# A change to a kernel

A Trainium2 kernel in Tile. Each change is traced through the code before it is run; then its result is given, and at the end why.

## The inputs

The reference program's inputs, by name, type and shape:

~~~text
L0_attn_x: float32 [8, 512, 512]
L0_attn_w_attn: float32 [512, 1536]
L0_attn_b_attn: float32 [1536]
L0_attn_w_proj: float32 [512, 512]
L0_attn_b_proj: float32 [512]
L0_ffn_w_fc: float32 [2048, 512]
L0_ffn_w_proj: float32 [512, 2048]
~~~

## The kernel

This version passes the check below. Parts that the changes do not touch are left out, as marked.

~~~python
from contextlib import ExitStack
import concourse.bass as bass
import concourse.tile as tile
from concourse import mybir
from concourse.bass import ts
from concourse.masks import make_causal_mask, make_identity
from concourse._compat import with_exitstack
F32 = mybir.dt.float32
F32R = mybir.dt.float32r
F16 = mybir.dt.float16
BF16 = mybir.dt.bfloat16
I32 = mybir.dt.int32
AF = mybir.ActivationFunctionType
# ... lines 14 to 20 stand in the diff
THETA = 10000.0
EPS_LN = 1e-5
# ... lines 23 to 32 stand in the diff
    tc: tile.TileContext,
    x: bass.AP,
    w_attn: bass.AP,
    b_cols: bass.AP,
    w_proj: bass.AP,
    b_proj: bass.AP,
    w_fcT: bass.AP,
    w_outT: bass.AP,
    rope: bass.AP,
    rope_cols: bass.AP,
    out: bass.AP,
):
    nc = tc.nc
    B, T, E = x.shape
    FF = w_fcT.shape[1]
    NT = T // P
    NE = E // P
    NF = FF // P
# ... lines 51 to 62 stand in the diff
    small = ctx.enter_context(tc.tile_pool(name="small", bufs=3))
    ps_sc = ctx.enter_context(tc.tile_pool(name="ps_sc", bufs=2, space=PSUM))
    ps_mm = ctx.enter_context(tc.tile_pool(name="ps_mm", bufs=4, space=PSUM))
    def row_tile():
        return rowp.tile([P, 512], F32, tag="row", name="row")
    def mm_tile():
        return ps_mm.tile([P, 512], F32, tag="mm", name="mm")
    def sc_tile():
        return ps_sc.tile([P, 2, 512], F32, tag="sc", name="sc")
    def tiny(n=1, name="tiny"):
        return small.tile([P, n], F32, tag=f"{name}{n}", name=name)
    def f(ap):
        return ap.bitcast(F32)
    ident = const.tile([P, P], F32)
    make_identity(nc, ident)
    ident_r = const.tile([P, P], F32R)
    nc.vector.tensor_copy(ident_r, ident)
    ident_b = const.tile([P, P], BF16)
    make_identity(nc, ident_b)
    mask_b = const.tile([P, P], BF16)
    make_causal_mask(nc, mask_b, mask_val=MASKED)
    ones = const.tile([P, P], F32)
    nc.gpsimd.memset(ones, 1.0)
    mhalf = const.tile([P, 1], F32)
# ... lines 87 to 94 stand in the diff
        mv = tiny(2, "mv")
        for j, r in enumerate(rows):
# ... lines 97 to 110 stand in the diff
    cs = x1p.tile([P, 2, E // 2], F32, tag="x1", name="cs")
    def qk_biases():
        n = 2 * NE
        t = tiny(n, "bt")
        nc.vector.tensor_tensor(bqk, bcol[:, 0:n], rcol[:, 0:n], ALU.mult)
        nc.vector.tensor_tensor(t, bcol[:, n : 2 * n], rcol[:, n : 2 * n], ALU.mult)
        nc.vector.tensor_tensor(bqk, bqk, t, ALU.add)
    def rotate(dst, w, c, s, eng):
        wv = w.rearrange("p s (f two) -> p s f two", two=2)
        dv = dst.rearrange("p s (f two) -> p s f two", two=2)
        a, bb = wv[:, :, :, 0], wv[:, :, :, 1]
        shape = [P, w.shape[1], w.shape[2] // 2]
        c, s = (t[:, None, :].to_broadcast(shape) for t in (c, s))
        for n, (x1, x2, op) in enumerate(((c, s, ALU.subtract), (s, c, ALU.add))):
            t = pp.tile([P, 2, *shape[1:]], F32, tag="p", name="rope")
# ... lines 126 to 145 stand in the diff
        rot = x1p.tile([P, NE, P], F32, tag="x1", name="rot")
# ... lines 147 to 176 stand in the diff
            nc.tensor.matmul(
                vi[:, k : k + 1], ex[0:1, ts(k, P)], ones[0:1, 0:1], start=True, stop=True
            )
        nc.vector.tensor_copy(vinv, vi[:, :NE])
# ... lines 181 to 202 stand in the diff
        nc.sync.dma_start(out=bp_bc, in_=b_proj.partition_broadcast(P))
        add = mm_tile()
        for k in range(NE):
            bv = pp.tile([P, P], F32, tag="p", name="bv")
            nc.vector.tensor_scalar(
                bv, ones, bcol[:, 4 * NE + k : 4 * NE + k + 1], None, ALU.mult
            )
            nc.tensor.matmul(add, bv, raw[:, k, :], start=(k == 0), stop=(k == NE - 1))
# ... lines 211 to 218 stand in the diff
    def pieces(n):
        src = (w_fcT, w_outT)[n].rearrange("(c p) f -> p c f", p=P)
        dst = (wfc, wout)[n]
        for i in range(NF):
            c, f0 = divmod(i * 512, src.shape[2])
            t = tp.tile([P, 512], F32, tag=f"qT8{i % 2}", name="tw")
            nc.sync.dma_start(out=t, in_=src[:, c, f0 : f0 + 512])
            yield i, t, dst[:, c, f0 : f0 + 512]
    tsums = [const.tile([P, NF], F32, tag=f"tsum{n}", name="tsum") for n in range(2)]
    def magnitudes(n):
        for i, t, _ in pieces(n):
            nc.scalar.activation(t, t, AF.Abs, accum_out=tsums[n][:, i : i + 1])
            yield
    def thresholds(n):
        rows = const.tile([P, 1], F32, tag=f"tps{n}", name="tps")
        nc.vector.tensor_reduce(rows, tsums[n], AX.X, ALU.add)
        tot = mm_tile()
        nc.tensor.matmul(tot[:, 0:1], ones, rows, start=True, stop=True)
        inv_n = 1.0 / (E * FF)
        half = const.tile([P, 1], F32, tag=f"thalf{n}", name="thalf")
        nhalf = const.tile([P, 1], F32, tag=f"tnhalf{n}", name="tnhalf")
        gq = const.tile([P, 1], F32, tag=f"tgq{n}", name="tgq")
        nc.vector.tensor_scalar(half, tot[:, 0:1], inv_n, EPS_BIT, ALU.mult, ALU.add)
        nc.vector.tensor_scalar(half, half, 0.5, None, ALU.mult)
        nc.vector.tensor_scalar(nhalf, half, -1.0, None, ALU.mult)
        nc.vector.tensor_scalar(gq, tot[:, 0:1], inv_n, 1.0 / Q_S, ALU.mult, ALU.mult)
        gqs[n], thr[n] = gq, (half, nhalf)
    def ternarize(n):
        for i, t, d in pieces(n):
            half, nhalf = thr[n]
            neg = tp.tile([P, 512], BF16, tag=f"q{i % 2}", name="neg")
            nc.vector.tensor_scalar(neg, t, nhalf, None, ALU.is_lt)
            nc.vector.scalar_tensor_tensor(d, t, half, neg, ALU.is_gt, ALU.subtract)
# ... lines 252 to 291 stand in the diff
                n = 0
                for hw, hx in PASSES:
# ... lines 294 to 301 stand in the diff
                        n += 1
                        if n == 6:
# ... lines 304 to 324 stand in the diff
                        yield
            bias = bqk[:, s * NG + g : s * NG + g + 1]
            hi, lo = (src[:, 1, :], src[:, 0, :]) if s == 0 else (src[:, 2, :], src[:, 3, :])
            nc.scalar.activation(hi, ps, AF.Identity, bias=bias)
            nc.vector.scalar_tensor_tensor(lo, ps, bias, f(hi), ALU.add, ALU.subtract)
            yield
    def stack(u):
        st, src = stacks[u % NST], srcs.pop(u)
        for j in range(2):
            rows = slice((u % 2 * 2 + j) * HD, (u % 2 * 2 + j + 1) * HD)
            for n, sl in enumerate((slice(1, 3), slice(1, 4, 2), slice(0, 3, 2))):
                nc.sync.dma_start(out=f(st[ts(n, HD), j, :, :]), in_=f(src[rows, sl, :]))
        yield
    def maxima(u):
        st, nmx = stacks[u % NST], nmxs[u % 2]
        nm = small.tile([P, NT, 2], F32, tag="nmax", name="nmax")
        for i in range(NT):
            n = (i + 1) * P
            sc = sc_tile()
            for j in range(2):
                nc.tensor.matmul(
                    sc[:, j, : max(n, 256)],
                    st[0:KR, j, 0, ts(i, P)],
                    st[0:KR, j, 1, : max(n, 256)],
                    start=True,
                    stop=False,
                )
# ... lines 352 to 377 stand in the diff
        def key_block(dst, j, c, q0):
            nc.tensor.matmul(
                dst, st[:, j, 1, ts(c, P)], st[:, j, 0, q0 * P :], start=True, stop=False
            )
        for j in range(2):
            ps = sc_tile()
            for c in range(2):
                key_block(ps[:, c, : T - c * P], j, c, c)
                nc.tensor.matmul(ps[:, c, :P], mask_b, ident_b, start=False, stop=True)
            flat = ps.rearrange("p c q -> p (c q)")
            halves.append(exps(flat[:, : 7 * P], [7 * P]))
            yield
        ps = sc_tile()
        for j in range(2):
            key_block(ps[:, j, : 2 * P], j, 3, 2)
            nc.tensor.matmul(ps[:, j, P : 2 * P], mask_b, ident_b, start=False, stop=True)
            key_block(ps[:, j, 2 * P :], j, 2, 2)
            nc.tensor.matmul(ps[:, j, 2 * P : 3 * P], mask_b, ident_b, start=False, stop=True)
        halves.append(exps(ps[:, :, P:], [2, 3 * P]))
        yield
    def weighted(u):
        b, p = divmod(u, NPAIR)
        halves = probs.pop(u)
        if p % 2 == 0:
            ons[b, p // 2] = act1.tile([P, NT, P], F32, tag="on", name="on")
        on = ons[b, p // 2]
        vt = vts[p // 4 * NT : (p // 4 + 1) * NT]
        for j in range(2):
            h = (2 * p + j) % 8
            o = ps_mm.tile([P, NT, 2 * HD + 1], F32, tag="mm", name="o")
            for i in range(NT):
                blocks = []
                for c in range(i + 1):
                    for half in range(2):
                        if c < 2:
                            t = halves[j][half]
                            at = i * P if c == 0 else (3 + i) * P
                        else:
                            t = halves[2][half][:, j, :]
                            at = 0 if c == 3 else (i - 1) * P
                        blocks.append((t[:, at : at + P], vt[c][:, h, :]))
                for n, (pt, v) in enumerate(blocks):
                    nc.tensor.matmul(
                        o[:, i, :], pt, v, start=(n == 0), stop=(n == len(blocks) - 1)
                    )
            rs = tiny(NT, "rs")
            nc.vector.reciprocal(rs, o[:, :, 2 * HD])
            os_ = small.tile([P, NT, HD], F32, tag="os", name="os", bufs=2)
            nc.vector.tensor_reduce(
                os_,
                o[:, :, : 2 * HD].rearrange("p i (a d) -> p i d a", a=2),
                AX.X,
                ALU.add,
            )
# ... lines 432 to 438 stand in the diff
            )
# ... lines 440 to 450 stand in the diff
        nc.gpsimd.tensor_scalar(nm, mv[:, 0:1], -1.0, None, ALU.mult)
        if scale is None:
            inv_sqrt(r, mv[:, 1:2], EPS_LN)
        else:
            nc.gpsimd.tensor_scalar(r, mv[:, 1:2], scale, scale, ALU.mult, ALU.mult)
            inv_sqrt(r, r, EPS_LN)
            nc.gpsimd.tensor_scalar(r, r, scale, None, ALU.mult)
        return nm, r
# ... lines 459 to 470 stand in the diff
                n += 1
# ... lines 472 to 478 stand in the diff
        nc.sync.dma_start(out=x1, in_=x[b, ts(i, P), :])
        nc.gpsimd.tensor_tensor(x1, x1, y, ALU.add)
        x1s[b, i] = x1
        yield
    def scale_of(top):
        s = tiny(name="qs")
        nc.vector.reciprocal(s, top)
        nc.vector.tensor_scalar(s, s, Q_S, None, ALU.mult)
        return s
    def quantised_T(rows, s, q=None, qT=None):
        n = rows.shape[1] // P
        if q is None:
            q = [tp.tile([P, n * P], F16, tag=f"q{h}", name="q") for h in range(2)]
        if qT is None:
            qT = [
                tp.tile([P, n, P], F16, tag=f"qT{n}{h}", name="qT", bufs=1 if n == NE else 2)
                for h in range(2)
            ]
        nc.vector.tensor_scalar(rows, rows, s, Q_S, ALU.mult, ALU.min)
        nc.scalar.copy(q[0], rows)
        nc.vector.scalar_tensor_tensor(q[1], rows, -Q_S, q[0], ALU.max, ALU.subtract)
        for h in range(2):
            nc.sync.dma_start_transpose(out=qT[h], in_=q[h])
        return qT
    ff = {}
    def ff_front(b, c, spare=False):
        x1 = x1s[b, c]
        mv = stats(x1)
        nm = tiny(name="nm")
        nc.vector.tensor_scalar(nm, mv[:, 0:1], -1.0, None, ALU.mult)
        xs = row_tile()
        nc.gpsimd.tensor_scalar(xs, x1, nm, 1.0, ALU.add, ALU.mult)
        top = tiny(name="top")
        nc.vector.tensor_reduce(top, xs, AX.X, ALU.max, apply_absolute_value=True)
        r1, v2, sc = tiny(name="r1"), tiny(name="v2"), tiny(name="fsc")
        inv_sqrt(r1, mv[:, 1:2], EPS_LN)
        nc.gpsimd.tensor_scalar(v2, mv[:, 1:2], r1, r1, ALU.mult, ALU.mult)
        inv_sqrt(v2, v2, EPS_BIT)
        nc.gpsimd.tensor_scalar(sc, top, r1, v2, ALU.mult, ALU.mult)
        nc.gpsimd.tensor_scalar(sc, sc, gqs[0], None, ALU.mult)
        qT = None
        if spare:
            t = act1.tile([P, 2, NE, P], F16, tag="on", name="qT")
            qT = [t[:, half] for half in range(2)]
        ff[b, c] = [quantised_T(xs, scale_of(top), qT=qT), sc]
        yield
    def ff_expand(b, c, spare=False):
# ... lines 526 to 536 stand in the diff
        pss = []
        for o2 in range(2):
            ps = sc_tile()
            pss.append(ps)
            for o1 in range(2):
                o = 2 * o2 + o1
                for n in range(2 * NE):
                    nc.tensor.matmul(
                        ps[:, o1, :],
                        xsT[n // NE][:, n % NE, :],
                        wfc[:, n % NE, ts(o, 512)],
                        start=(n == 0),
                        stop=(n == 2 * NE - 1),
                    )
            nc.scalar.activation(
                h[:, ts(o2, 1024)],
                ps.rearrange("p a f -> p (a f)"),
                AF.Gelu,
                scale=sc,
                accum_out=hsum[:, o2 : o2 + 1],
            )
            yield
        nm = tiny(name="hnm")
        nc.vector.tensor_scalar(nm, hsum[:, 0:1], hsum[:, 1:2], -1.0 / FF, ALU.add, ALU.mult)
        hsq, htop = tiny(2, "hsq"), tiny(2, "htop")
        for o2 in range(2):
            hh = h[:, ts(o2, 1024)]
            nc.gpsimd.tensor_scalar(hh, hh, nm, 1.0, ALU.add, ALU.mult)
            nc.vector.tensor_reduce(
                htop[:, o2 : o2 + 1], hh, AX.X, ALU.max, apply_absolute_value=True
            )
        for o2 in range(2):
            junk = tp.tile([P, 1024], BF16, tag="q0", name="junk")
            nc.scalar.activation(
                junk, h[:, ts(o2, 1024)], AF.Square, accum_out=hsq[:, o2 : o2 + 1]
            )
        top = tiny(name="htop")
        nc.vector.tensor_reduce(top, htop, AX.X, ALU.max)
        s = scale_of(top)
        r, sc = tiny(name="hr"), tiny(name="hsc")
        nc.gpsimd.tensor_scalar(r, hsq[:, 0:1], hsq[:, 1:2], 1.0 / FF, ALU.add, ALU.mult)
        inv_sqrt(r, r, EPS_BIT)
        nc.gpsimd.tensor_scalar(sc, top, r, gqs[1], ALU.mult, ALU.mult)
        yield
        hTs = []
        for o2 in range(2):
            hTs.append(quantised_T(h[:, ts(o2, 1024)], s, q[o2], qT[o2]))
            yield
        ff[b, c] = [hTs, sc]
    def ff_contract(b, c):
        hTs, sc = ff.pop((b, c))
        ps = mm_tile()
        n = 0
        for o2, hT in enumerate(hTs):
            for half in range(2):
                for k in range(NF // 2):
                    nc.tensor.matmul(
                        ps,
                        hT[half][:, k, :],
                        wout[:, o2 * NF // 2 + k, :],
                        start=(n == 0),
                        stop=(n == 2 * NF - 1),
                    )
                    n += 1
                    if n % 4 == 0:
                        yield
        nm, r = norm_coeffs(stats(ps), sc)
        y = row_tile()
        nc.vector.tensor_scalar(y, ps, nm, r, ALU.add, ALU.mult)
        nc.gpsimd.tensor_tensor(y, y, x1s.pop((b, c)), ALU.add)
        nc.sync.dma_start(out=out[b, ts(c, P), :], in_=y)
        yield
    def step(gen):
        return next(gen, None)
    def run(*gens):
        for gen in gens:
            for _ in gen:
                pass
    def weave(main, fill):
        n = 0
        for k, m in enumerate(main):
            step(m)
            while n * len(main) < (k + 1) * len(fill):
                step(fill[n])
                n += 1
    xTs, srcs, probs, ons, oTs, x1s = {}, {}, {}, {}, {}, {}
    NU = B * NPAIR
    idle = iter(())
    def body():
        nc.sync.dma_start(
            out=cs.rearrange("p a f -> p (a f)"),
            in_=rope.rearrange("a f -> (a f)").partition_broadcast(P),
        )
        X1 = prepare_x(0)
        run_some(X1, 2)
        make_qk_weights(0, 0)
        make_qk_weights(1, 0)
        nc.sync.dma_start(out=bcol, in_=b_cols)
        nc.sync.dma_start(out=rcol, in_=rope_cols)
        qk_biases()
        run(X1)
        fill_constants()
        make_qk_weights(0, 1)
        QK = queries_keys(0, 0)
        run_some(QK, 4)
        make_qk_weights(1, 1)
        run(QK, stack(0), stack(1), queries_keys(0, 1))
        M, S = idle, maxima(0)
        run_some(S, NT)
        make_v_weights()
        run(values(0, 0))
        T = [ternarize(0), ternarize(1)]
        for u in range(NU):
            b, p = divmod(u, NPAIR)
            M, S = S, maxima(u + 1) if u + 1 < NU else idle
            A = probabilities(u)
            W = weighted(u - 1) if u else idle
            G = gather(*divmod((u - 3) // 2, NG)) if p % 2 and u > 2 else idle
            if u + 2 < NU:
                run(stack(u + 2))
            fill = []
            if p in (1, 3):
                fill += [queries_keys(b, (p + 3) // 2)] * 8
            if p == 4:
                fill += [values(b, 1)] * 8
            if b + 1 < B:
                if p in (5, 7):
                    fill += [queries_keys(b + 1, (p - 5) // 2)] * 8
                if p == 3:
                    X1 = prepare_x(b + 1)
                if p == 4:
                    fill += [X1] * 4
                if p == 6:
                    fill += [values(b + 1, 0)] * 8
            P0 = idle
            if b:
                if p == 1:
                    P0 = project(b - 1, 0)
                if p == 2:
                    for i in range(1, NT):
                        fill += [project(b - 1, i)] * 2
            fb, n = divmod(u - NPAIR - 2, NPAIR)
            X = ff_expand(fb, n // 2) if fb >= 0 and n % 2 == 0 else idle
            C = ff_contract(fb, n // 2) if fb >= 0 and n % 2 else idle
            run_some(M, 1)
            if p:
                run_some(X, 2)
            if fb >= 0 and n % 2 and n < NPAIR - 1:
                run(ff_front(fb, n // 2 + 1))
            if p == 0:
                weave([X, S, X, S, S, A, W, S, A, W, A], fill)
            else:
                weave([S, S, G, S, S, P0, P0, A, W, A, W, A], fill)
            run(P0)
            if p == 1 and b:
                run(ff_front(b - 1, 0))
            if p == 3 and b + 1 < B:
                run_some(X1, 2)
            weave([C] * 8, [])
            run(X, C)
            run(*fill)
            if u < 2:
                run(magnitudes(u))
            if u in (0, 2):
                make_qk_weights(0, u // 2 + 2)
                make_qk_weights(1, u // 2 + 2)
            if u == 3:
                make_proj_weights()
                thresholds(0)
                thresholds(1)
            if 4 <= u < 8:
                run_some(T[(u - 4) // 2], 8)
        tail()
    def run_some(gen, n):
        for _ in range(n):
            step(gen)
    def tail():
        b = B - 1
        X = ff_expand(b - 1, 3)
        W = weighted(NU - 1)
        run(ff_front(b - 1, 3)) if (b - 1, 3) not in ff else None
        weave([X, W, X, W], [])
        run(X)
        run(gather(b, NG - 1), project(b, 0), ff_front(b, 0), project(b, 1), ff_front(b, 1, True))
        run(ff_contract(b - 1, 3), project(b, 2), project(b, 3))
        Xs = [ff_expand(b, c, c % 2 == 1) for c in range(NT)]
# ... lines 723 to 735 left out
):
# ... lines 737 to 739 left out
    freqs = np.float32(THETA) ** -(np.arange(0, HD, 2, dtype=np.float32) / np.float32(HD))
# ... lines 741 to 744 left out
    rope_cols = np.concatenate(
        [np.tile(t.reshape(-1, P).T, (1, 2)) for t in per_column], axis=1
    )
    cols = np.asarray(L0_attn_b_attn).reshape(-1, P).T
    n_qk = cols.shape[1] // 3 * 2
    swapped = cols[:, :n_qk].reshape(P // 2, 2, n_qk)[:, ::-1].reshape(P, n_qk)
    b_cols = np.concatenate([cols[:, :n_qk], swapped, cols[:, n_qk:]], axis=1)
    given = {
# ... lines 753 to 757 left out
        "w_fcT": np.asarray(L0_ffn_w_fc).T,
        "w_outT": np.asarray(L0_ffn_w_proj).T,
# ... lines 760 to 764 left out
    for name, a in given.items():
        a = np.ascontiguousarray(a)
        arrays[f"in_{name}"] = a
        args.append(
            nc.dram_tensor(
                f"in_{name}", a.shape, mybir.dt.from_np(a.dtype), kind="ExternalInput"
            ).ap()
        )
    args.append(nc.dram_tensor("out", given["x"].shape, F32, kind="ExternalOutput").ap())
# ... lines 774 to 777 left out
~~~

## The check

Each version is built for the chip and then run in the instruction-level simulator with its race detector on. The run must end, and the outputs must be finite and agree with the reference within bounds. A version can fail by a data race, a semaphore race, a deadlock, NaN or inf, wrong values, a read of memory that it has not written, or a refusal by the build. The simulator fills memory that was never written with NaN and refuses most reads of bytes that still belong to an earlier tile. Tile gives a tile its slot at its first write; tiles of one tag take their slots in the order in which the code first writes them, while other ready work may be reordered; a deadlock over slots is found when the kernel is built. The race detector takes semaphore waits and drains, with what follows from them, as order. Queue order serves between TensorE's matmuls and transposes, except in the row-tile case below; on another engine it does not order a compute instruction's write after an earlier compute instruction's read, whatever the distance. It also counts as data races, when nothing orders them, two engines on one PSUM bank and 32-partition quadrant, reads included; two matmuls from different row tiles of one tiling mode into one bank and quadrant; and two Pool instructions in which different Q7 cores both read or both write the same 16 partitions, the cores being counted from each operand's start partition. A wait on an engine's compute instruction covers its earlier compute instructions. Most reads of SBUF or PSUM bytes last written under another tensor's name are refused, padding included.

## Change 1, to the kernel above

~~~diff
--- before.py
+++ after.py
@@ -14,7 +14,6 @@
 ALU = mybir.AluOpType
 AX = mybir.AxisListType
 PSUM = bass.MemoryType.PSUM
-DRAM = bass.MemoryType.DRAM
 P = 128
 N_HEAD = 16
 HD = 32
@@ -23,10 +22,12 @@
 EPS_BIT = 1e-6
 Q_B = 128.0
 Q_S = 32768.0
-MASKED = -float(2.0**100)
+MASKED = -float(2.0**126)
+X_S = 2.0**10
+V_S = 2.0**5
 EXP_SHIFT = 5.5
 KR = 3 * HD
-KM = KR + 8
+KM = KR + 16
 @with_exitstack
 def block_kernel(
     ctx: ExitStack,
@@ -51,12 +52,10 @@
     NG = N_HEAD // 4
     NPAIR = N_HEAD // 2
     const = ctx.enter_context(tc.tile_pool(name="const", bufs=1))
-    dram = ctx.enter_context(tc.tile_pool(name="dram", bufs=1, space=DRAM))
-    wp_ = ctx.enter_context(tc.tile_pool(name="wp_", bufs=3))
     x1p = ctx.enter_context(tc.tile_pool(name="x1p", bufs=4))
     act1 = ctx.enter_context(tc.tile_pool(name="act1", bufs=1))
     srcp = ctx.enter_context(tc.tile_pool(name="srcp", bufs=1))
-    hp_ = ctx.enter_context(tc.tile_pool(name="hp", bufs=1))
+    hp_ = ctx.enter_context(tc.tile_pool(name="hp", bufs=2))
     pp = ctx.enter_context(tc.tile_pool(name="pp", bufs=2))
     rowp = ctx.enter_context(tc.tile_pool(name="rowp", bufs=4))
     tp = ctx.enter_context(tc.tile_pool(name="tp", bufs=2))
@@ -87,8 +86,8 @@
     nc.gpsimd.memset(mhalf, -0.5)
     shift = const.tile([P, 1], F32)
     nc.gpsimd.memset(shift, EXP_SHIFT)
-    def inv_sqrt(dst, var, eps):
-        nc.gpsimd.tensor_scalar(dst, var, eps, None, ALU.add)
+    def inv_sqrt(dst, var, eps, times=1.0):
+        nc.gpsimd.tensor_scalar(dst, var, eps, times**-2, ALU.add, ALU.mult)
         nc.gpsimd.tensor_tensor(dst, dst, mhalf, ALU.pow)
     def stats(*rows):
         st = small.tile([P, 4, 6], F32, tag="st", name="st")
@@ -97,14 +96,14 @@
             nc.vector.bn_stats(st[:, j, :], r)
         nc.vector.bn_aggr(mv, st[:, : len(rows), :])
         return mv
-    def split(dst_hi, dst_lo, src):
-        nc.scalar.copy(dst_hi, src)
-        nc.vector.tensor_tensor(dst_lo, src, f(dst_hi), ALU.subtract)
-    def transpose4(rows):
-        tr = mm_tile()
-        for k in range(NE):
-            nc.tensor.transpose(tr[:, ts(k, P)], rows[:, ts(k, P)], ident)
-        return tr
+    def top_of(dst, ps, rows):
+        m = tiny(name="wm")
+        nc.vector.tensor_reduce(m, rows, AX.X, ALU.max, apply_absolute_value=True)
+        nc.tensor.matmul(ps, ones, m, start=True, stop=True)
+        nc.vector.tensor_scalar(dst, ps, 2.0**-34, None, ALU.max)
+        nc.vector.tensor_scalar(
+            dst.bitcast(I32), dst.bitcast(I32), 0x7F800000, None, ALU.bitwise_and
+        )
     bcol = const.tile([P, 5 * NE], F32)
     rcol = const.tile([P, 4 * NE], F32)
     bqk = const.tile([P, 2 * NG], F32)
@@ -126,20 +125,14 @@
             eng.tensor_tensor(t[:, 0], a, x1, ALU.mult)
             eng.tensor_tensor(t[:, 1], bb, x2, ALU.mult)
             eng.tensor_tensor(dv[:, :, :, n], t[:, 0], t[:, 1], op)
-    w_dram, w_made = {}, {}
-    def w_tile():
-        return wp_.tile([P, 1024], F32R, tag="w", name="wt")
-    def keep(key, wt):
-        w_dram[key] = dram.tile([P, 1024], F32, tag=f"wd{key}", name="wd")
-        nc.sync.dma_start(out=w_dram[key], in_=f(wt))
-        w_made[key] = wt
-    def weights(key):
-        if key in w_made:
-            return w_made.pop(key)
-        wt = w_tile()
-        nc.sync.dma_start(out=f(wt), in_=w_dram[key])
-        return wt
     wr = w_attn.rearrange("(c p) f -> p c f", p=P)
+    wqk = {
+        (s, g): const.tile([P, 2, E], F16, tag=f"w{'qk'[s]}{g}", name="wqk")
+        for s in range(2)
+        for g in range(NG)
+    }
+    qk_top = const.tile([P, 2 * NG], F32)
+    e_scale = const.tile([P, NG], F32)
     def make_qk_weights(s, g):
         w = x1p.tile([P, NE, P], F32, tag="x1", name="wraw")
         nc.sync.dma_start(out=w, in_=wr[:, :, s * E + g * P : s * E + (g + 1) * P])
@@ -147,30 +140,41 @@
         at = slice(g * P // 2, (g + 1) * P // 2)
         rotate(rot, w, cs[:, 0, at], cs[:, 1, at], nc.gpsimd if s and g > 1 else nc.vector)
         rot = rot.rearrange("p c f -> p (c f)")
-        wt = w_tile()
-        nc.scalar.copy(wt[:, 0:512], rot)
-        nc.vector.tensor_tensor(wt[:, 512:1024], rot, f(wt[:, 0:512]), ALU.subtract)
-        keep(f"{'qk'[s]}{g}", wt)
-    def qk_weights(s, g):
-        return weights(f"{'qk'[s]}{g}").rearrange("p (h k f) -> p h k f", h=2, k=NE)
+        n = s * NG + g
+        top, sc = tiny(name="wtop"), tiny(name="wsc")
+        top_of(top, mm_tile()[:, 0:1], rot)
+        nc.vector.reciprocal(sc, top)
+        nc.vector.tensor_scalar(sc, sc, 2.0**14, None, ALU.mult)
+        nc.vector.tensor_scalar(qk_top[:, n : n + 1], top, 2.0**-14 / X_S, None, ALU.mult)
+        nc.vector.tensor_scalar(
+            bqk[:, n : n + 1], bqk[:, n : n + 1], sc, X_S, ALU.mult, ALU.mult
+        )
+        if s:
+            nc.vector.tensor_tensor(
+                e_scale[:, g : g + 1], qk_top[:, g : g + 1], qk_top[:, n : n + 1], ALU.mult
+            )
+        hi, lo = (wqk[s, g][:, h, :] for h in range(2))
+        nc.scalar.activation(hi, rot, AF.Copy, scale=sc)
+        nc.vector.scalar_tensor_tensor(lo, rot, sc, hi, ALU.mult, ALU.subtract)
     vinv = const.tile([P, NE], F32)
+    wv = [const.tile([P, NE, E], F16, tag=f"wv{h}", name="wv") for h in range(2)]
     def make_v_weights():
         raw = hp_.tile([P, NE, E], F32, tag="h", name="wvraw")
         nc.sync.dma_start(out=raw, in_=wr[:, :, 2 * E : 3 * E])
         tot = mm_tile()
         for k in range(NE):
-            wabs = pp.tile([P, E], F32, tag="p", name="wabs")
-            nc.scalar.activation(wabs, raw[:, k, :], AF.Abs)
-            nc.tensor.matmul(tot, ones, wabs, start=(k == 0), stop=(k == NE - 1))
-        bnd = x1p.tile([P, E], F32, tag="x1", name="bnd")
+            sq = pp.tile([P, E], F32, tag="p", name="sq")
+            nc.scalar.activation(sq, raw[:, k, :], AF.Square)
+            nc.tensor.matmul(tot, ones, sq, start=(k == 0), stop=(k == NE - 1))
+        vs = x1p.tile([P, E], F32, tag="x1", name="vs")
         ex = x1p.tile([P, E], F32, tag="x1", name="ex")
-        nc.vector.tensor_scalar(bnd, tot, float(E) ** 0.5 * 1.001, 2.0**-90, ALU.mult, ALU.max)
+        nc.vector.tensor_scalar(vs, tot, float(E) * 1.01, 2.0**-100, ALU.mult, ALU.max)
+        nc.gpsimd.tensor_tensor(vs, vs, mhalf.to_broadcast([P, E]), ALU.pow)
         nc.vector.tensor_scalar(
-            ex.bitcast(I32), bnd.bitcast(I32), 0x7F800000, None, ALU.bitwise_and
+            vs.bitcast(I32), vs.bitcast(I32), 0x7F800000, None, ALU.bitwise_and
         )
-        vs = bnd
-        nc.vector.reciprocal(vs, ex)
-        nc.vector.tensor_scalar(vs, vs, 2.0**14, None, ALU.mult)
+        nc.vector.reciprocal(ex, vs)
+        nc.vector.tensor_scalar(vs, vs, 2.0**14 * V_S, None, ALU.mult)
         nc.vector.tensor_scalar(ex, ex, 2.0**-14, None, ALU.mult)
         vi = mm_tile()
         for k in range(NE):
@@ -181,22 +185,12 @@
         for half in range(2):
             at = slice(half * 256, (half + 1) * 256)
             w = raw[:, :, at]
-            nc.vector.tensor_tensor(
-                w, w, vs[:, None, at].to_broadcast([P, NE, 256]), ALU.mult
-            )
-            wts = [w_tile() for _ in range(2)]
-            hi, lo = (wt.rearrange("p (k f) -> p k f", k=NE) for wt in wts)
-            nc.scalar.copy(hi, w)
-            nc.vector.tensor_tensor(lo, w, f(hi), ALU.subtract)
-            for h in range(2):
-                keep(f"v{half}{h}", wts[h])
-                if half:
-                    w_made.pop(f"v{half}{h}")
-    def v_weights(half):
-        return [weights(f"v{half}{h}").rearrange("p (k f) -> p k f", k=NE) for h in range(2)]
+            nc.vector.tensor_tensor(w, w, vs[:, None, at].to_broadcast([P, NE, 256]), ALU.mult)
+            nc.scalar.copy(wv[0][:, :, at], w)
+            nc.vector.tensor_tensor(wv[1][:, :, at], w, wv[0][:, :, at], ALU.subtract)
     bp_bc = const.tile([P, E], F32)
-    wph = const.tile([P, NE, E], F32R)
-    wpl = const.tile([P, NE, E], F32R)
+    wp = [const.tile([P, NE, E], F16, tag=f"wp{h}", name="wp") for h in range(2)]
+    p_scale = const.tile([P, 1], F32)
     def make_proj_weights():
         raw = hp_.tile([P, NE, E], F32, tag="h", name="wpraw")
         nc.sync.dma_start(out=raw, in_=w_proj.rearrange("(c p) f -> p c f", p=P))
@@ -211,8 +205,13 @@
         nc.vector.scalar_tensor_tensor(bp_bc, add, float(E) ** -0.5, bp_bc, ALU.mult, ALU.add)
         for k in range(NE):
             nc.vector.tensor_scalar(raw[:, k, :], raw[:, k, :], vinv[:, k : k + 1], None, ALU.mult)
-        nc.scalar.copy(wph, raw)
-        nc.vector.tensor_tensor(wpl, raw, f(wph), ALU.subtract)
+        top, sc = tiny(name="wtop"), tiny(name="wsc")
+        top_of(top, mm_tile()[:, 0:1], raw.rearrange("p k f -> p (k f)"))
+        nc.vector.reciprocal(sc, top)
+        nc.vector.tensor_scalar(sc, sc, 2.0**14, None, ALU.mult)
+        nc.vector.tensor_scalar(p_scale, top, float(E) ** -0.5 * 2.0**-14, None, ALU.mult)
+        nc.scalar.activation(wp[0], raw, AF.Copy, scale=sc)
+        nc.vector.scalar_tensor_tensor(wp[1], raw, sc, wp[0], ALU.mult, ALU.subtract)
     wfc = const.tile([P, NE, FF], BF16)
     wout = const.tile([P, NF, E], BF16)
     gqs, thr = {}, {}
@@ -252,40 +251,49 @@
             yield
     NST = 3
     stacks = [const.tile([KM, 2, 2, T], F32R, tag=f"st{n}", name="st") for n in range(NST)]
-    nmxs = [const.tile([P, KR + 64], F32R, tag=f"nmx{n}", name="nmx") for n in range(2)]
+    nmxs = [const.tile([P, KR + 4 * 17], F32R, tag=f"nmx{n}", name="nmx") for n in range(2)]
     vts = [
         const.tile([P, N_HEAD // 2, 2 * HD + 1], F16, tag=f"vt{n}", name="vt") for n in range(2 * NT)
     ]
     def fill_constants():
-        for st in stacks:
-            for j in range(2):
-                nc.gpsimd.memset(f(st[KR:KM, j, 1, :]), 1.0)
+        for j in range(2):
+            own = tiny(name="own")
+            cols = ident[:, KR:KM].rearrange("p (h j i) -> p h j i", h=2, j=2)[:, :, j, :]
+            nc.vector.tensor_reduce(own, cols, AX.XY, ALU.add)
+            for st in stacks:
+                nc.gpsimd.tensor_scalar(
+                    st[KR:KM, j, 1, :],
+                    ones[KR:KM, 0:1].to_broadcast([KM - KR, T]),
+                    own[KR:KM, :],
+                    None,
+                    ALU.mult,
+                )
         for t in nmxs:
             nc.gpsimd.memset(f(t), 0.0)
         for t in vts:
             nc.gpsimd.memset(t[:, :, 2 * HD : 2 * HD + 1], 1.0)
     def prepare_x(b):
-        xT = xTs[b] = [act1.tile([P, NE, T], F32R, tag=f"xT{h}", name="xT") for h in range(2)]
-        xns = []
-        for c in range(NT + 2):
-            if c >= 2:
-                tr = transpose4(xns[c - 2]).rearrange("p (k t) -> p k t", t=P)
-                at = ts(c - 2, P)
-                split(xT[0][:, :, at], xT[1][:, :, at], tr)
-            if c < NT:
-                xn = row_tile()
-                nc.sync.dma_start(out=xn, in_=x[b, ts(c, P), :])
-                mv = stats(xn)
-                r, nm = tiny(name="r"), tiny(name="nm")
-                inv_sqrt(r, mv[:, 1:2], EPS_LN)
-                nc.gpsimd.tensor_scalar(nm, mv[:, 0:1], -1.0, None, ALU.mult)
-                nc.gpsimd.tensor_scalar(xn, xn, nm, r, ALU.add, ALU.mult)
-                xns.append(xn)
-            yield
+        xT = xTs[b] = [act1.tile([P, NT, NE, P], F16, tag=f"xT{h}", name="xT") for h in range(2)]
+        for c in range(NT):
+            xn = row_tile()
+            nc.sync.dma_start(out=xn, in_=x[b, ts(c, P), :])
+            mv = stats(xn)
+            r, nm = tiny(name="r"), tiny(name="nm")
+            inv_sqrt(r, mv[:, 1:2], EPS_LN, X_S)
+            nc.gpsimd.tensor_scalar(nm, mv[:, 0:1], -1.0, None, ALU.mult)
+            nc.gpsimd.tensor_scalar(xn, xn, nm, r, ALU.add, ALU.mult)
+            yield
+            halves_T(xn, [t[:, c] for t in xT])
+            yield
+    def halves_T(rows, dst):
+        q = [tp.tile([P, rows.shape[1]], F16, tag=f"hT{h}", name="hT") for h in range(2)]
+        nc.scalar.copy(q[0], rows)
+        nc.gpsimd.tensor_tensor(q[1], rows, q[0], ALU.subtract)
+        for h in range(2):
+            nc.sync.dma_start_transpose(out=dst[h], in_=q[h])
     PASSES = ((0, 0), (1, 0), (0, 1))
     def values(b, half):
             xT = xTs[b]
-            w = v_weights(half)
             for c in range(NT):
                 vt = vts[half * NT + c]
                 ps = mm_tile()
@@ -294,8 +302,8 @@
                     for k in range(NE):
                         nc.tensor.matmul(
                             ps[:, :256],
-                            xT[hx][:, k, ts(c, P)],
-                            w[hw][:, k, :],
+                            xT[hx][:, c, k, :],
+                            wv[hw][:, k, half * 256 : (half + 1) * 256],
                             start=(n == 0),
                             stop=(n == 3 * NE - 1),
                         )
@@ -304,21 +312,28 @@
                             yield
                 v = ps[:, :256].rearrange("p (h d) -> p h d", d=HD)
                 hi = vt[:, :, 0:HD]
-                nc.scalar.copy(hi, v)
-                nc.vector.tensor_tensor(vt[:, :, HD : 2 * HD], v, hi, ALU.subtract)
+                back = 1.0 / (X_S * V_S)
+                nc.scalar.activation(hi, v, AF.Copy, scale=back)
+                nc.vector.scalar_tensor_tensor(
+                    vt[:, :, HD : 2 * HD], v, back, hi, ALU.mult, ALU.subtract
+                )
                 yield
     def queries_keys(b, g):
         xT = xTs[b]
         src = srcp.tile([P, 4, T], F32R, tag="src", name="src")
         srcs[b * NPAIR + 2 * g] = srcs[b * NPAIR + 2 * g + 1] = src
         for s in range(2):
-            w = qk_weights(s, g)
+            w = wqk[s, g].rearrange("p h (k f) -> p h k f", f=P)
             ps = mm_tile()
             n = 0
             for hw, hx in PASSES:
                 for k in range(NE):
                     nc.tensor.matmul(
-                        ps, w[:, hw, k, :], xT[hx][:, k, :], start=(n == 0), stop=(n == 3 * NE - 1)
+                        ps,
+                        w[:, hw, k, :],
+                        xT[hx][:, :, k, :],
+                        start=(n == 0),
+                        stop=(n == 3 * NE - 1),
                     )
                     n += 1
                     if n % 3 == 0 and n < 3 * NE:
@@ -352,26 +367,26 @@
                 nc.tensor.matmul(sc[:, j, ts(i, P)], ident_b, mask_b, start=False, stop=True)
             nc.vector.tensor_reduce(nm[:, i, :], sc[:, :, :n], AX.X, ALU.max, negate=True)
             yield
-        d = nmx[:, KR:].rearrange("p (j s) -> p j s", s=32)
-        hi, lo = d[:, :, 0:28:9], d[:, :, 4:32:9]
-        nmT = nm.rearrange("p i j -> p j i")
-        nc.vector.tensor_copy(hi, nmT)
-        nc.vector.tensor_tensor(lo, nmT, f(hi), ALU.subtract)
-        for j in range(2):
-            tr = ps_mm.tile([P, T], F32R, tag="mm", name="mT")
-            for i in range(NT):
-                at = (j * NT + i) * 8
-                nc.tensor.transpose(tr[:KM, ts(i, P)], nmx[:, at : at + KM], ident_r)
-            nc.scalar.copy(st[KR:KM, j, 0, :], f(tr[KR:KM, :]))
+        d = nmx[:, KR:].rearrange("p (i s) -> p i s", s=17)
+        hi, lo = d[:, :, 0:8:4], d[:, :, 8:16:4]
+        nc.vector.tensor_copy(hi, nm)
+        nc.vector.tensor_tensor(lo, nm, f(hi), ALU.subtract)
+        tr = ps_mm.tile([P, T], F32R, tag="mm", name="mT")
+        for i in range(NT):
+            nc.tensor.transpose(tr[:KM, ts(i, P)], nmx[:, i * 16 : i * 16 + KM], ident_r)
+        rows = f(tr[KR:KM, None, :]).to_broadcast([KM - KR, 2, T])
+        nc.scalar.copy(st[KR:KM, :, 0, :], rows)
         yield
     def probabilities(u):
         st = stacks[u % NST]
         halves = probs[u] = []
+        g = u % NPAIR // 2
+        scale = e_scale[:, g : g + 1]
         def exps(ps, shape):
             p = pp.tile([P, *shape], F32, tag="p", name="p")
             hi = pp.tile([P, *shape], F16, tag="ph", name="ph", bufs=4)
             lo = pp.tile([P, *shape], F16, tag="pl", name="pl", bufs=4)
-            nc.scalar.activation(p, ps, AF.Exp, bias=shift)
+            nc.scalar.activation(p, ps, AF.Exp, bias=shift, scale=scale)
             nc.scalar.copy(hi, p)
             (nc.gpsimd if len(shape) == 1 else nc.vector).tensor_tensor(lo, p, hi, ALU.subtract)
             return hi, lo
@@ -432,7 +447,7 @@
             nc.vector.scalar_tensor_tensor(
                 on[:, :, ts(h % 4, HD)],
                 os_,
-                float(E) ** -0.5,
+                1.0,
                 rs[:, :, None].to_broadcast([P, NT, HD]),
                 ALU.mult,
                 ALU.mult,
@@ -440,11 +455,8 @@
             yield
     def gather(b, g):
         on = ons.pop((b, g))
-        tr = mm_tile()
-        for i in range(NT):
-            nc.tensor.transpose(tr[:, ts(i, P)], on[:, i, :], ident)
-        oT = oTs[b, g] = [act1.tile([P, T], F32R, tag=f"oT{g}{h}", name="oT") for h in range(2)]
-        split(oT[0], oT[1], tr)
+        oT = oTs[b, g] = [act1.tile([P, NT, P], F16, tag=f"oT{g}{h}", name="oT") for h in range(2)]
+        halves_T(on.rearrange("p i f -> p (i f)"), oT)
         yield
     def norm_coeffs(mv, scale=None):
         nm, r = tiny(name="nm"), tiny(name="r")
@@ -459,12 +471,12 @@
     def project(b, i):
         ps = mm_tile()
         n = 0
-        for w, half in ((wph, 0), (wpl, 0), (wph, 1)):
+        for hw, ho in PASSES:
             for k in range(NE):
                 nc.tensor.matmul(
                     ps,
-                    oTs[b, k][half][:, ts(i, P)],
-                    w[:, k, :],
+                    oTs[b, k][ho][:, i, :],
+                    wp[hw][:, k, :],
                     start=(n == 0),
                     stop=(n == 3 * NE - 1),
                 )
@@ -472,7 +484,7 @@
                 if n == 6:
                     yield
         y = row_tile()
-        nc.vector.tensor_tensor(y, ps, bp_bc, ALU.add)
+        nc.vector.scalar_tensor_tensor(y, ps, p_scale, bp_bc, ALU.mult, ALU.add)
         nm, r = norm_coeffs(stats(y))
         nc.gpsimd.tensor_scalar(y, y, nm, r, ALU.add, ALU.mult)
         x1 = x1p.tile([P, E], F32, tag="x1", name="x1")
@@ -526,11 +538,13 @@
         xsT, sc = ff.pop((b, c))
         q = qT = [None, None]
         if spare:
-            h = act1.tile([P, FF], F32, tag="xT0", name="h")
+            h = hp_.tile([P, FF], F32, tag="h", name="h")
             t = srcp.tile([P, 2, 2, FF // 2], F16, tag="src", name="q")
             q = [[t[:, o2, half] for half in range(2)] for o2 in range(2)]
-            t = act1.tile([P, 2, 2, NF // 2, P], F16, tag="xT1", name="qT")
-            qT = [[t[:, o2, half] for half in range(2)] for o2 in range(2)]
+            qT = []
+            for o2 in range(2):
+                t = act1.tile([P, 2, NF // 2, P], F16, tag=f"xT{o2}", name="qT")
+                qT.append([t[:, half] for half in range(2)])
         else:
             h = hp_.tile([P, FF], F32, tag="h", name="h")
         hsum = tiny(2, "hsum")
~~~

### Trace

1. Hunks, in order.
   - Head: DRAM goes; MASKED is -2^126; X_S is 2^10, V_S is 2^5; KM is 112.
   - Pools: `dram` and `wp_` go; `hp` has 2 bufs.
   - `inv_sqrt` gains `times`; `split` and `transpose4` go; `top_of` arrives.
   - Weights: `wqk` has 8 F16 const tiles; `qk_top` and `e_scale` are new; `make_qk_weights` scales `bqk` in place.
   - V and projection: `wv`, `wp`, `p_scale`; the norm comes from squares.
   - Constants: `own` selects key rows; `nmx` is 164 wide.
   - `prepare_x`, `gather`: F16 halves through DMA transposes, tag `hT`.
   - `values`, `queries_keys`, `project`: new layouts and scales.
   - `maxima`: one set of transposes for both j. `exps` takes a scale.
   - `ff_expand` spare: `h` in `hp`, `qT` in the two `xT` slots.

2. Space. Savings per partition: `wp_` 12288, wph/wpl to `wp` 8192, xT 8192, oT 8192, so 36864. Additions: wqk 16384, wv 8192, hp 8192, hT 4096, so 36864. The net is zero before small tiles. With 32-byte padding, const sums to about 104768, x1p 8192, act1 18432, srcp 8192, hp 16384, pp 21504, rowp 8192, tp 22528, and small (21 tiny tags at 96 bytes, plus st, nmax and os) 3424. The total is 211616 bytes against about 208 KiB. It fits by about 1.2 KiB. PSUM: 2 x 2 + 4 = 8 banks, as before.

3. `inv_sqrt(..., X_S)`: (var + eps) x 2^-20, then power -0.5, gives 2^10 x rstd. Normalised x at 2^10 times a few tens stays below 65504. Both operands are in SBUF on Pool, which is legal.

4. `top_of`: `ones` times the row maxima gives their sum on every partition, floored to a power of two by the mask 0x7F800000. The sum is at least the maximum, so |w|/top < 2 and |w| x 2^14/top < 2^15, which F16 holds. VectorE reads PSUM with one tensor input.

5. Score scale. Weights carry 2^14/top and x carries 2^10; `qk_top` is top x 2^-24; `e_scale` is the product for q and k. `make_qk_weights(0, g)` always precedes `(1, g)`, so `qk_top[:, g]` is written first. The smallest scale is (2^-34 x 2^-24)^2 = 2^-116; -2^126 then becomes -1024, whose exp is 0. The mask holds.

6. Is `bqk` written when `make_qk_weights` scales it? The new lines are `nc.vector.tensor_scalar(bqk[:, n : n + 1], bqk[:, n : n + 1], sc, X_S, ALU.mult, ALU.mult)`. The only other writer is `qk_biases`, through `nc.vector.tensor_tensor(bqk, bcol[:, 0:n], rcol[:, 0:n], ALU.mult)`. In `body`, which no hunk touches, the order is `make_qk_weights(0, 0)`, `make_qk_weights(1, 0)`, the DMAs into `bcol` and `rcol`, then `qk_biases()`.
   - First call: n = 0. The instruction reads column 0 of `bqk`, which nothing has written. Its own output is the tile's first write, so the slot exists but the bytes hold NaN fill.
   - Second call: n = NG = 4; column 4, the same.
   - Then `qk_biases` overwrites all eight columns. The NaN vanishes, but columns 0 and 4 lack sc x X_S, so the g = 0 biases would be far too small beside scaled scores.
   - Later calls, g = 1, 2, 3, come after `qk_biases` and are sound.
   Tile keeps dependencies in traced order, so `qk_biases` cannot move ahead of the scaling: its write is a later write after a read of the same bytes. The read of unwritten bytes therefore occurs on every schedule.

7. Does anything earlier fill `bqk`? It is `const.tile([P, 2 * NG], F32)`; no printed memset or copy touches it, and the lines between the top of the file and that point all appear in the listing or diff. The suspicion stands.

8. `fill_constants`. `ident[:, 96:112]` splits as h 2, j 2, i 4; for j = 0 `own` is 1 on rows 96-99 and 104-107, for j = 1 on 100-103 and 108-111. The Pool `tensor_scalar` operands all start at partition 96 and `ones` is written before.

9. `maxima`. Hi for (i, j) sits at 96 + 17i + 4j, lo 8 further. The window starts at 16i, so hi lands on row 96 + i + 4j and lo on row 104 + i + 4j. For i = 0, j = 0: row 96. For i = 1, j = 1: row 101. For i = 3, j = 1: rows 103 and 111. Neighbour i - 1 falls at relative i - 17 + 12 at most, -2 for i = 3, below row 96; neighbour i + 1 starts at 17 + i. The last window ends at 160 of 164. Rows match `own`; the layout is right.

10. `values`: `vs` <= 1/(sqrt(E) norm), so |w| vs x 2^19 is at most 2^19/22.6, about 23200, and fits F16. After `back` the value is at most 2^14. `vinv` undoes 2^14/ex, and `p_scale` returns E^-0.5, removed from `weighted`. The `pow` on Pool reads only SBUF.

11. Transposed layouts: `dma_start_transpose` writes [P, 4, 128] from [P, 512] F16, the form that `quantised_T` uses; `xT[hx][:, c, k, :]` and `xT[hx][:, :, k, :]` give 128 and 512 columns. The Trainium skill's DMA page says two transposing streams can corrupt each other; all of these issue from `nc.sync`, one stream.

12. Slots. `cs`, `w`, `rot` take three of four x1 slots; `cs`, `vs`, `ex` likewise. The spare `h` rotates through two `hp` slots, and spare `qT` needs 4 KiB in each `xT` slot, exactly the slot size. No cycle is visible.

13. Weighing. The certain fault is the scaling of `bqk` columns 0 and 4 before their first write. It comes in the opening instructions, before any output. NaN on the way and wrong g = 0 biases are its consequences, the latter only if execution went on. The build looks legal, with thin space. The forecast is a refused read of never-written memory in `make_qk_weights(0, 0)`.

Verdict before the run: it reads memory that it has not written, or goes out of bounds (chance of passing: 4 in 100).

### Result

The version read memory that it had not written, or went out of bounds.

~~~text
RuntimeError: Attempt to read data for sbuf tensor bqk_113 (id: 15) accessed memory that's uninitialized
~~~

## Trying a fix

Step 6 already found it: the `bqk_113` of the message is the tile `bqk`, and the first `make_qk_weights(0, 0)` scales column 0 before `qk_biases()` writes it. A repair must write `bqk` before either g = 0 scaling; moving the two loads with `qk_biases()` also keeps those factors.

~~~diff
--- before.py
+++ after.py
@@ -644,9 +644,9 @@
         X1 = prepare_x(0)
         run_some(X1, 2)
-        make_qk_weights(0, 0)
-        make_qk_weights(1, 0)
         nc.sync.dma_start(out=bcol, in_=b_cols)
         nc.sync.dma_start(out=rcol, in_=rope_cols)
         qk_biases()
+        make_qk_weights(0, 0)
+        make_qk_weights(1, 0)
         run(X1)
         fill_constants()
~~~

All eight columns of `bqk` are written before the first scaling, and each is then scaled once. No tile is added, so the space total stands. The early stop may hide another fault: `fill_constants` now runs Pool `tensor_scalar` from partition 96, so its cores are counted from there, and core 0 reads and writes partitions which core 6 serves in full-height Pool instructions. That race weighs most against a pass. Chance of passing: 54 in 100.

The patched version passed the check.

The run confirms the reorder: the unwritten read is gone and the outputs agree within bounds; it was not run on a chip. The patch cures the fault and keeps the whole change. The two g = 0 bias scalings now come after the loads of `bcol` and `rcol`, as any right order requires. The other six calls already follow `qk_biases()`. The Pool race that the forecast feared in `fill_constants` was not reported.

## Why change 1 failed

The deciding rule, that memory must be written before it is read, comes from the check. Before the change this order was harmless, because `make_qk_weights` did not touch `bqk`.

A chip would be harmed too, by the code's own order (not run). The first reads would take stale bytes, and `qk_biases` would then overwrite all eight columns. Columns 0 and 4 would lack the factor `sc` times `X_S`, while the g = 0 weights and x carry it, so those biases would be far too small.

The trace in hindsight. Step 6 decided it, and step 7 closed the search for an earlier writer. The first result confirms the unwritten read and that the build accepts the kernel. The wrong g = 0 biases of step 6 were not reached in the failing version; the patched version does not have them, because its calls follow `qk_biases()`. The message does not give the column; column 0 is likely, being read first.

To carry over. When a change makes a helper update a shared tile in place, check every call of that helper against the call that first fills the tile, including calls in driver code the diff leaves alone. Check too whether a later fill would overwrite the update.
